# Relational graph network: gated edge messages, then per-relation forward and backward aggregation

A Trainium2 kernel in raw Bass, and a series of changes to it. Each change is traced through the code, then its result is given.

The 100000 edges are cut into `ST` = 196 supertiles of 512, and the 3125 nodes into `NB` = 25 blocks of 128 kept in `acc`. For the per-relation forward pass, Pool gathers projected rows into six `gbuf` slots. The tensor engine multiplies them by one-hot matrices that the Vector engine builds in `compare1`, and `add1` adds the sums into block `lo` of `acc` and, where a window spans more blocks, into `lo + 1` to `hi`. Between these steps the Vector engine also sorts edge keys with `max` and `match_replace`. Semaphores carry the ordering: `s_agg[1]` counts finished products, `s_add[1]` main adds, and `s_xadd[1]` and `s_xagg[1]` the further blocks, with Pool giving `s_add[1]` 1 and `s_agg[1]` 2 at the start.

## The inputs

The reference program's inputs, by name, type and shape:

~~~text
x: float32 [3125, 256]
src: int32 [100000]
dst: int32 [100000]
edge_attr_64: float32 [100000, 64]
edge_type_16: int32 [100000]
L0_gnn_W1: float32 [320, 256]
L0_gnn_b1: float32 [256]
L0_gnn_W2: float32 [256, 256]
L0_gnn_b2: float32 [256]
L0_gnn_Wg: float32 [320, 256]
L0_gnn_bg: float32 [256]
L0_gnn_gamma: float32 [256]
L0_gnn_beta: float32 [256]
L1_gnn_Wf: float32 [16, 256, 256]
L1_gnn_Wb: float32 [16, 256, 256]
L1_gnn_loop_weight: float32 [256, 256]
L1_gnn_forward_bias: float32 [256]
L1_gnn_backward_bias: float32 [256]
L1_gnn_self_bias: float32 [256]
~~~

## The kernel

This version passes the check below. Parts that the changes do not touch are left out, as marked.

~~~python
import concourse.bass as bass
from concourse import mybir
from contextlib import ExitStack
F32 = mybir.dt.float32
F32R = mybir.dt.float32r
I32 = mybir.dt.int32
ALU = mybir.AluOpType
ACT = mybir.ActivationFunctionType
AX = mybir.AxisListType
RMAX = bass.bass_isa.ReduceOp.max
P = 128
NODES, H, DE, RELS = 3125, 256, 64, 16
EDGES = 100000
NB = -(-NODES // P)
NPAD = NB * P
LAST = NODES - (NB - 1) * P
J = 4
SE = J * P
ST = -(-EDGES // SE)
COLS = ST * J
HK = H // P
AW = H + 2
NQ = RELS
EPS = 1e-5
NW = 12
XA = 10
GB = 5
TS = 4
OB = 6
SI = COLS // 8
# ... lines 31 to 34 left out
RG = 4
RI = P // RG
RR = COLS // RG
RP = ST // RG
GS = 4
QS = 24
RS = 12
HS = 6
RF = 6
FB = 3
# ... lines 45 to 48 left out
def gnn_program(nc, x, dst_l, src_l, typ_l, ea_t, W1, b1, W2, b2, Wg, bg, gamma, beta,
                Wrel, Wl, fbias, bbias, sbias, out):
    ptab = nc.dram_tensor("ptab", (NPAD, 2 * H), F32, kind="Internal").ap()
    proj = [nc.dram_tensor(f"proj{d}", (RELS * NPAD, H), F32, kind="Internal").ap() for d in range(2)]
    sorted1 = nc.dram_tensor("sorted1", (P, COLS), F32, kind="Internal").ap()
    sorted2 = nc.dram_tensor("sorted2", (P, COLS), F32, kind="Internal").ap()
    ctx = ExitStack()
    with ctx:
        def sb(name, shape, dt=F32):
            return ctx.enter_context(nc.sbuf_tensor(name, shape, dt))
        def pb(name, shape):
            return ctx.enter_context(nc.psum_tensor(name, shape, F32))
        def sem(name):
            return ctx.enter_context(nc.semaphore(name))
# ... lines 63 to 127 left out
        HALVES = (slice(0, DE), slice(DE, 2 * DE))
# ... lines 129 to 140 left out
        PARTS = ((1, 0), (0, 1), (0, 0))
# ... lines 142 to 225 left out
        def past(s, n):
            return not isinstance(s, int) or s >= n
        def group(g):
            return range(GB * g, GB * (g + 1))
        def turned(k, b):
            bank = (pa[:, 0, 0:H], pa[:, 1, 0:H], pc[:, 2, :])[b % (3 if k else 2)]
            return bank.rearrange("p (k n) -> p k n", k=HK)
        def evacuate(eng, copy, q, b):
            n = b % 5
            eng.wait_ge(s_proj, NB * q + b + 1)
            if b >= 5:
                eng.wait_ge(s_pst[n], 16 * (5 * q + b // 5))
            elif past(q, 1):
                eng.wait_ge(s_pst[n], 16 * 5 * q)
            copy(pstage[n].rearrange("p r f -> p (r f)"), pslots[b % 3]).then_inc(s_pev[n], 1)
        def supertiles(eng):
            yield 0, 0, 0
            yield 1, 1, 0
            with eng.Fori(0, ST // 2 - 1) as i:
                yield 2 * i + 2, 0, i + 1
                yield 2 * i + 3, 1, i + 1
        def windows_of(eng, k, s, n):
            _, words = nc.values_load_multi_w_load_instructions(
                win[k][0:1, bass.ds(s, n)], engines=(eng.engine,), min_val=0, max_val=(1 << 24) - 1,
                skip_runtime_bounds_check_because="the program packs them")
            return [(bounded(eng, w & 31), bounded(eng, (w >> 5) & 31), (w >> 10) & 0x3FFF) for w in words]
        def bounded(eng, v):
            return eng.snap(nc.s_assert_within(v, 0, NB - 1, skip_runtime_bounds_check_because="they are blocks' numbers"))
        def quads(eng):
            for n in range(GS):
                yield n, n, 0
            with eng.Fori(1, ST // GS) as i:
                for n in range(GS):
                    yield GS * i + n, n, i
        def sixteens(eng):
            def sixteen(i):
                for m in range(2 * RF):
                    yield 2 * RF * i + GS + m, (GS + m) % RF, 2 * i + (GS + m) // RF, (GS + m) % (2 * RF)
            for n in range(GS):
                yield n, n, 0, n
            yield from sixteen(0)
            with eng.Fori(1, (ST - GS) // (2 * RF) - 1) as i:
                yield from sixteen(i)
            yield from sixteen((ST - GS) // (2 * RF) - 1)
        def twelves(eng):
            def twelve(i):
                for m in range(RS):
                    yield RS * i + GS + m, (GS + m) % RS, i + (GS + m) // RS
# ... lines 274 to 280 left out
        def _(sp):
# ... lines 282 to 298 left out
            def load_weights(q, par):
                for kk in range(HK):
                    sp.dma_start(wraw[:, par, kk, :, :],
                                 wv[bass.ds(q, 1), :, kk, :, :].rearrange("q p r f -> (q p) r f")).then_inc(s_wrel[par], 16)
            def store_projections(q, d):
                for b in range(NB):
                    n = b % 5
                    sp.wait_ge(s_pev[n], 5 * q + b // 5 + 1)
                    sp.dma_start(pv[d][bass.ds(q - d * (NQ // 2), 1), :, b, :, :].rearrange("q p r f -> (q p) r f"),
                                 pstage[n]).then_inc(s_pst[n], 16)
# ... lines 309 to 317 left out
            load_weights(1, 1)
            sp.wait_ge(s_add[0], ST)
            sp.dma_start(wlraw.rearrange("p (k f) -> p k f", k=HK), Wl.rearrange("(k p) f -> p k f", p=P)).then_inc(s_w2, 16)
            with sp.Fori(0, NQ // 4) as i:
# ... lines 322 to 349 left out
        def _(pool):
# ... lines 351 to 356 left out
            def reduce_windows(k):
                pool.wait_ge(s_wmm[k], 1)
                nc.gpsimd.partition_all_reduce(wall[k].rearrange("p a s -> p (a s)"),
                                               wred.rearrange("p a s -> p (a s)"), P, RMAX).then_inc(s_wall[k], 1)
            pool.sem_inc(s_add[1], 1)
            pool.sem_inc(s_agg[1], 2)
            for k in range(3):
                for c, more in ((s_xoh[k], 0), (s_xagg[k], 0), (s_xadd[k], 1)):
# ... lines 365 to 371 left out
            def gather_nodes(s, n):
                if past(s, 2):
                    pool.wait_ge(s_u, s - 1)
                    pool.wait_ge(s_gsum, s - 1)
                pool.wait_ge(s_plan, s if past(s, 2) else 1)
                pool.sem_inc(s_go, 1)
                for j in range(J):
                    if j == J // 2 and past(s, 3):
                        pool.wait_ge(s_msg, s - 2)
                        pool.sem_inc(s_go, 1)
# ... lines 382 to 384 left out
                    if not isinstance(s, int) or s + 2 < ST:
                        of = s + 2 if isinstance(s, int) else pool.snap(nc.s_assert_within(s + 2, 0, ST - 1, skip_runtime_bounds_check_because="the last are left out"))
                        last = nc.gpsimd.tensor_copy(slot[:, (n + 2) % GS, j:j + 1], src_t[:, bass.ds(J * of + j, 1)])
                        if j == J - 1:
                            last.then_inc(s_plan, 1)
            for n in range(GS):
                gather_nodes(n, n)
            with pool.Fori(1, ST // GS - 1) as i:
                for n in range(GS):
                    gather_nodes(GS * i + n, n)
            for n in range(GS):
                gather_nodes(ST - GS + n, n)
            pool.wait_ge(s_zero[0], 1)
            def copy_index(slots, at, j, rows, s, done):
                s = s if isinstance(s, int) else pool.snap(nc.s_assert_within(s, 0, ST - 1, skip_runtime_bounds_check_because="the last are left out"))
                last = nc.gpsimd.tensor_copy(slots[:, at, j:j + 1], rows[:, bass.ds(J * s + j, 1)])
                if j == J - 1:
                    last.then_inc(done, 1)
            def ends(s, ahead):
                return isinstance(s, int) and s + ahead >= ST
            nc.gpsimd.tensor_copy(gslot[:, 0:RF, :].rearrange("p a j -> p (a j)"), row_src[:, 0:RF * J]).then_inc(s_rows, 1)
            for n in range(5):
                pool.wait_ge(s_pst[n], 16 * 5 * (NQ // 2))
            for s, n, rnd, at in sixteens(pool):
                if past(s, RF):
                    pool.wait_ge(s_agg[1], s - RF + 4)
                    pool.wait_ge(s_rows, s - RF + 2)
                else:
                    pool.wait_ge(s_rows, 1)
                    if s == RF - 1:
                        pool.wait_ge(s_self, NB)
                pool.sem_inc(s_go, 1)
                for j in range(J):
                    pool.indirect_dma_start(gbuf[n][:, j, :], None, proj[0][:, :],
                                            bass.IndirectOffsetOnAxis(ap=gslot[:, at, j:j + 1], axis=0)
                                            ).then_inc(s_gath[1][n], 16)
                    if not ends(s, RF):
                        copy_index(gslot, (at + RF) % (2 * RF), j, row_src, s + RF, s_rows)
            reduce_windows(1)
            nc.gpsimd.tensor_copy(gslot2[:, 0:RS - GS, :].rearrange("p a j -> p (a j)"), row_dst[:, 0:(RS - GS) * J]).then_inc(s_rows2, 1)
            for n in range(5):
                pool.wait_ge(s_pst[n], 16 * 5 * NQ)
            for s, n, rnd in twelves(pool):
                if past(s, RS):
                    pool.wait_ge(s_agg[2], s - RS + 2)
                pool.wait_ge(s_rows2, s - RS + GS + 2 if past(s, RS - GS) else 1)
                pool.sem_inc(s_go, 1)
                for j in range(J):
# ... lines 433 to 435 left out
                    if not ends(s, RS - GS):
                        if j == 0 and past(s, GS):
                            pool.wait_ge(s_gath[2][(n - GS) % RS], 16 * J * (rnd + 1 if n >= GS else rnd))
                        copy_index(gslot2, (n - GS) % RS, j, row_dst, s + RS - GS, s_rows2)
        @block.scalar
        def _(act):
            def sqrt_var(k, g, b0, b1_):
                act.wait_ge(s_var[k], g + 1)
                nc.scalar.activation(rstd[:, b0:b1_], mv[:, b0:b1_, 1], ACT.Sqrt, bias=eps_t[:, 0:1]).then_inc(s_std[k], 1)
            def normalise(k, b, src, func):
                if k == 0 and b in (0, XA):
                    act.wait_ge(s_norm[k], 1 + b // XA)
                elif k == 2 and b % GB == 0:
                    act.wait_ge(s_norm[k], b // GB + 1)
                nc.scalar.activation(acc[:, b, 0:H], src[:, b, 0:H], func, bias=nmr[:, b:b + 1],
                                     scale=rstd[:, b:b + 1]).then_inc(s_h[k], 1)
# ... lines 452 to 464 left out
            def table_high(b):
                act.wait_ge(s_tr[0], b + 1)
                if b >= 2:
                    act.wait_ge(s_tab, b - 1)
                nc.scalar.copy(hTt[:, b % 2, 0, :, :], pa[:, b % 2, 0:H].rearrange("p (k n) -> p k n", k=HK)).then_inc(s_thi, 1)
            act.wait_ge(s_wt, 64)
            nc.scalar.copy(wtops[:, 0, :, :], wtop).then_inc(s_wthi, 1)
            sqrt_var(0, 0, 0, XA)
            normalise(0, 0, res, ACT.Relu)
# ... lines 474 to 480 left out
            def features_high(s, par, pair):
                act.wait_ge(s_ea[par], 16 * (pair + 1))
                if past(s, 2):
                    act.wait_ge(s_u, s - 1)
                    act.wait_ge(s_g, s - 1)
                nc.scalar.copy(eas[:, par, 0, :], ea[:, par, :]).then_inc(s_eah, 1)
            def relu_high(s, par):
                act.wait_ge(s_u, s + 1)
# ... lines 489 to 493 left out
            def gates(s, par):
                act.wait_ge(s_gsum, s + 1)
                nc.scalar.activation(gate[:, par, :, :], gate[:, par, :, :], ACT.Sigmoid).then_inc(s_gate, 1)
            def messages_high(s, par):
                act.wait_ge(s_msg, s + 1)
                if past(s, 2):
                    act.wait_ge(s_add[0], s - 1)
                nc.scalar.copy(msg[:, par, 0, :, :], gate[:, par, :, :]).then_inc(s_mhi, 1)
            def l0_quad(r, first=False, last=False):
                for u in range(GS):
                    if not (last and u == GS - 1):
                        features_high(GS * r + u + 1, 1 - u % 2, 2 * r + (u + 1) // 2)
                    relu_high(GS * r + u, u % 2)
# ... lines 507 to 516 left out
            def transposed_high(b):
                act.wait_ge(s_tr[1], b + 1)
                nc.scalar.copy(hT[:, 0, :, b * P:(b + 1) * P], turned(1, b)).then_inc(s_hhi, 1)
            def relations(i, next_i):
                for u in range(2):
                    if next_i is True or u == 0:
                        weights_high(2 * i + u + 1, 1 - u, i + u)
                    for b in range(NB):
                        evacuate(act, nc.scalar.copy, 2 * i + u, b)
            def weights_high(q, par, half):
                act.wait_ge(s_wrel[par], 16 * HK * (half + 1))
                if past(q, 2):
                    act.wait_ge(s_proj, NB * (q - 1))
                nc.scalar.copy(wsp[:, par, 0, :, :].rearrange("p k f -> p (k f)"),
                               wraw[:, par, :, :, :].rearrange("p k r f -> p (k r f)")).then_inc(s_whi, 1)
            def node_group(g):
                if g < NB // GB:
                    sqrt_var(1, g, GB * g, GB * (g + 1))
                if g == 0:
                    weights_high(0, 0, 0)
                for n in range(GB + 1):
                    if 1 <= g <= NB // GB and n < GB:
                        normalise(2, group(g - 1)[n], res, ACT.Relu)
                    if g >= 2 and n < GB:
                        evacuate(act, nc.scalar.copy, 0, group(g - 2)[n])
                    if 1 <= g <= NB // GB and n >= 1:
                        transposed_high(group(g - 1)[n - 1])
                if g < NB // GB:
                    sqrt_var(2, g, GB * g, GB * (g + 1))
                elif g == NB // GB:
                    weights_high(1, 1, 0)
            for g in range(NB // GB + 2):
                node_group(g)
            weights_high(2, 0, 1)
            for b in range(NB):
                evacuate(act, nc.scalar.copy, 1, b)
            with act.Fori(1, NQ // 4) as i:
                relations(i, True)
            with act.Fori(NQ // 4, NQ // 2 - 1) as i:
                relations(i, True)
            relations(NQ // 2 - 1, False)
            for b in range(NB):
                act.wait_ge(s_mean, b + 1)
                nc.scalar.copy(acc[:, b, :], iota[:, 0:1].to_broadcast([P, AW])).then_inc(s_zero[1], 1)
        @block.tensor
        def _(pe):
            def transposes(k, b):
                pe.wait_ge(s_h[2 * k], b + 1)
                buffers = 3 if k else 2
                if b >= buffers:
                    pe.wait_ge(s_hT[k], b - buffers + 1)
# ... lines 568 to 570 left out
            def table(b):
# ... lines 572 to 574 left out
                for n, (a, c) in enumerate(PARTS):
                    for kk in range(HK):
                        last = nc.tensor.matmul(pu[:, b % 2, :], hTt[:, b % 2, a, kk, :], wtops[:, c, kk, :],
                                                start=(n == kk == 0), stop=(n == 2 and kk == HK - 1))
                last.then_inc(s_tab, 1)
            def own(b):
                if b >= 2:
                    pe.wait_ge(s_selfadd, b - 1)
                for n, (a, c) in enumerate(PARTS):
                    for kk in range(HK):
                        last = nc.tensor.matmul(pa[:, b % 2, 0:H], hT[:, a, kk, b * P:(b + 1) * P], w2s[:, c, kk, :],
                                                start=(n == kk == 0), stop=(n == 2 and kk == HK - 1))
                last.then_inc(s_self, 1)
            pe.wait_ge(s_memset, 1)
# ... lines 589 to 596 left out
            def core_bias(s):
                if past(s, 1):
                    pe.wait_ge(s_msg, s)
                for h, half in enumerate(HALVES):
                    nc.tensor.matmul(pc[:, 2 * h:2 * h + 2, :], ones_k[half, :], bias_k[half, 0:1, :].to_broadcast([DE, 2, H]),
                                     start=True, stop=False)
            def edge_products(s, par, pair):
# ... lines 604 to 606 left out
                for jj in range(2):
                    for n, (a, c) in enumerate(PARTS):
                        for h, half in enumerate(HALVES):
                            last = nc.tensor.matmul(pg[:, 2 * h + jj, :], eas[half, par, a, jj * P:(jj + 1) * P],
                                                    wbs[half, c, H:2 * H], start=(jj == n == 0), stop=(jj == 1 and n == 2))
                last.then_inc(s_g, 1)
                if past(s, 1):
                    pe.wait_ge(s_ulo, s)
                for kk in range(HK):
                    for n, (a, c) in enumerate(PARTS):
                        for h, half in enumerate(HALVES):
                            nc.tensor.matmul(pu[:, h, kk * SE // 2:(kk + 1) * SE // 2], wbs[half, c, kk * P:(kk + 1) * P],
                                             eas[half, par, a, :], start=(kk == n == 0), stop=False)
                if past(s, 2):
                    core_bias(s - 1)
                pe.wait_ge(s_gath[0][par], 16 * J * (pair + 1))
                for kk in range(HK):
                    for j in range(J):
                        at = kk * SE // 2 + j % 2 * P
                        last = nc.tensor.matmul(pu[:, j // 2, at:at + P], pbuf[:, par, j, kk * P:(kk + 1) * P],
                                                ident[:, :], is_transpose=True, start=False, stop=(kk == 1 and j % 2 == 1))
                last.then_inc(s_u, 1)
            def core(s, par):
# ... lines 630 to 644 left out
            def counted(par):
                return [msg_all[:, par, 0, :, :], msg[:, par, 1, :, :]]
            def sum_messages(s, par, w):
# ... lines 648 to 650 left out
                if past(s, 2):
                    pe.wait_ge(s_add[0], s - 1)
                pe.wait_ge(s_xadd[0], wx + lo + 1)
                products(pa[:, par, :], onehot0[:, par, :, :], counted(par)).then_inc(s_agg[0], 1)
            def sum_messages_further(par, w):
                lo, hi, wx = w
# ... lines 657 to 661 left out
            def sum_projections(s, n, rnd, w):
# ... lines 663 to 665 left out
                if past(s, FB):
                    pe.wait_ge(s_add[1], s - FB + 2)
                products(sums1[n % FB], onehot1[n], [gbuf[n]]).then_inc(s_agg[1], 1)
                with pe.If(hi > lo):
                    with pe.Fori(lo + 1, hi + 1) as b:
# ... lines 671 to 673 left out
            def sum_backward(s, n, rnd, w):
                lo, hi, wx = w
                def products2(out, keys):
                    for j in range(J):
                        last = nc.tensor.matmul(out[:, 0:AW], keys[:, j, :], raw2[:, n, j, :], start=(j == 0), stop=(j == J - 1))
                    return last
                pe.wait_ge(s_oh[2], s + 1)
                pe.wait_ge(s_gath[2][n], 16 * J * (rnd + 1))
                if past(s, 3):
                    pe.wait_ge(s_add[2], s - 2)
                for c in range(2):
                    last = products2(pair_sums[n % 3][:, c, :], onehot2[n % HS][:, :, c * P:(c + 1) * P])
                last.then_inc(s_agg[2], 1)
                with pe.If(hi > lo + 1):
                    with pe.Fori(lo + 2, hi + 1) as b:
# ... lines 689 to 728 left out
            def forward_relations(i):
                for u in range(2):
                    pe.wait_ge(s_wlo, 2 * i + u + 1)
                    for b in range(NB):
                        project(2 * i + u, u, b, 0)
# ... lines 734 to 772 left out
        def _(dve):
            n_link = [0]
            def link(ins):
                n_link[0] += 1
                ins.then_inc(s_dve, 1)
                dve.wait_ge(s_dve, n_link[0])
# ... lines 779 to 785 left out
            def ln_scales(k, g, b0, b1_):
                dve.wait_ge(s_std[k], g + 1)
                link(nc.vector.reciprocal(rstd[:, b0:b1_], rstd[:, b0:b1_]))
                nc.vector.scalar_tensor_tensor(out=nmr[:, b0:b1_], in0=mv[:, b0:b1_, 0], scalar=-1.0, in1=rstd[:, b0:b1_],
                                               op0=ALU.mult, op1=ALU.mult).then_inc(s_norm[k], 1)
# ... lines 791 to 800 left out
            def add_own(b):
                dve.wait_ge(s_self, b + 1)
                last = nc.vector.scalar_tensor_tensor(out=res[:, b, :], in0=pa[:, b % 2, 0:H], scalar=2.0,
                                                      in1=res[:, b, :], op0=ALU.mult, op1=ALU.add)
                last.then_inc(s_selfadd, 1)
            def window_extremes(k, blk):
                v = blk.rearrange("p (s j) -> p s j", j=J)
                nc.vector.tensor_reduce(wred[:, 0, :], v, AX.X, ALU.max)
                link(nc.vector.tensor_reduce(wred[:, 1, :], v, AX.X, ALU.min))
                nc.vector.tensor_scalar(wred[:, 1, :], wred[:, 1, :], -1.0, None, ALU.mult).then_inc(s_wmm[k], 1)
# ... lines 811 to 829 left out
            def split(parts, raw):
                link(nc.vector.tensor_copy(parts[0], raw))
                nc.vector.tensor_tensor(parts[1], raw, parts[0], ALU.subtract)
            def split_row(parts, raw, row=0):
                link(nc.vector.tensor_copy(parts, raw))
                link(nc.vector.tensor_tensor(raw, raw, parts, ALU.subtract))
                link(nc.vector.tensor_scalar(parts, parts, ident[row:row + 2, row:row + 1], None, ALU.mult))
                link(nc.vector.scalar_tensor_tensor(out=parts, in0=raw, scalar=ident[row:row + 2, row + 1:row + 2], in1=parts,
                                                    op0=ALU.mult, op1=ALU.add))
            def store_table(b):
                dve.wait_ge(s_tab, b + 1)
                if b >= TS:
                    dve.wait_ge(s_tabst[b % TS], 16 * (b // TS))
                nc.vector.tensor_tensor(tstage[:, b % TS, :], pu[:, b % 2, :], brow[:, :], ALU.add).then_inc(s_tabc, 1)
# ... lines 844 to 852 left out
            def edge_tables():
                nc.vector.tensor_copy(src_f[:, :], src_t[:, :])
                link(nc.vector.tensor_copy(scr[1], typ_i))
                link(nc.vector.tensor_scalar(scr[1], scr[1], float(NPAD), None, ALU.mult))
            def edge_rows():
                nc.vector.tensor_tensor(row_src[:, :], scr[1], src_f[:, :], ALU.add)
                link(nc.vector.tensor_tensor(row_dst[:, :], scr[1], dst_f[:, :], ALU.add))
            def edge_keys():
                link(nc.vector.tensor_scalar(key_i, src_t[:, :], 4096, 16, ALU.bitwise_or, ALU.logical_shift_left))
                link(nc.vector.tensor_tensor(key_i, key_i, row_dst[:, :], ALU.bitwise_or))
# ... lines 863 to 893 left out
            def add_gathered(s, par, pair):
                dve.wait_ge(s_g, s + 1)
                dve.wait_ge(s_gath[0][par], 16 * J * (pair + 1))
                if past(s, 2):
                    dve.wait_ge(s_mlo, s - 1)
                nc.vector.tensor_tensor(gate[:, par, :, :], pg[:, :, :], pbuf[:, par, :, H:2 * H], ALU.add).then_inc(s_gsum, 1)
            def features_low(s, par):
                dve.wait_ge(s_eah, s + 1)
                nc.vector.tensor_tensor(eas[:, par, 1, :], ea[:, par, :], eas[:, par, 0, :], ALU.subtract).then_inc(s_eal, 1)
            def relu_low(s, par):
                dve.wait_ge(s_relu, s + 1)
                nc.vector.scalar_tensor_tensor(out=uT[:, par, 1, :, :, :].rearrange("p h k e -> p h (k e)"), in0=pu[:, :, :], scalar=0.0,
                                               in1=uT[:, par, 0, :, :, :].rearrange("p h k e -> p h (k e)"),
                                               op0=ALU.max, op1=ALU.subtract).then_inc(s_ulo, 1)
            def one_hot(s, par, w):
                lo, hi, wx = w
                if past(s, 2):
                    dve.wait_ge(s_agg[0], s - 1)
                compare(par, lo, s).then_inc(s_oh[0], 1)
            def compare(at, b, s):
                return match_nodes(onehot0[:, at, :, :], iota[:, :], b, s, dst_f)
            def compare1(s, n, w):
                lo, hi, wx = w
                if past(s, GS):
                    dve.wait_ge(s_agg[1], s - RF + 3)
                match_nodes(onehot1[n], iota_p[:, 0:P], lo, s, dst_f).then_inc(s_oh[1], 1)
            def further1(b, s):
                match_nodes(further_onehot1, iota_p[:, 0:P], b, s, dst_f).then_inc(s_xoh[1], 1)
            def match_nodes(out, numbers, b, s, keys):
                _, _, width = out.shape
                return nc.vector.scalar_tensor_tensor(out=out, in0=numbers.unsqueeze(1).to_broadcast([P, J, width]), scalar=base[:, bass.ds(b, 1)],
                                                      in1=keys[:, bass.ds(J * s, J)].unsqueeze(2).to_broadcast([P, J, width]),
                                                      op0=ALU.add, op1=ALU.is_equal)
            def messages(s, par):
                dve.wait_ge(s_core, s + 1)
                dve.wait_ge(s_gate, s + 1)
                nc.vector.tensor_tensor(gate[:, par, :, :], gate[:, par, :, :], pc[:, :, :], ALU.mult).then_inc(s_msg, 1)
            def messages_low(s, par):
                dve.wait_ge(s_mhi, s + 1)
                if past(s, 2):
                    dve.wait_ge(s_add[0], s - 1)
                nc.vector.tensor_tensor(msg[:, par, 1, :, :], gate[:, par, :, :], msg[:, par, 0, :, :],
                                        ALU.subtract).then_inc(s_mlo, 1)
            def add1(s, n, w):
                lo, hi, wx = w
                def add_block(b):
                    dve.wait_ge(s_add[1], s + 2)
                    dve.wait_ge(s_xadd[1], wx + b)
                    dve.wait_ge(s_xagg[1], wx + b)
                    t = acc[:, bass.ds(b, 1), 0:H].rearrange("p o f -> p (o f)")
                    nc.vector.tensor_tensor(t, t, further_sums[:, 0:H], ALU.add).then_inc(s_xadd[1], 1)
                with dve.If(hi > lo):
                    further1(bounded(dve, lo + 1), s)
                dve.wait_ge(s_xadd[1], wx + lo + 1)
                dve.wait_ge(s_add[1], s + 1)
                dve.wait_ge(s_agg[1], s + 3)
                t = acc[:, bass.ds(lo, 1), 0:H].rearrange("p o f -> p (o f)")
                nc.vector.tensor_tensor(t, t, sums1[n % FB], ALU.add).then_inc(s_add[1], 1)
                with dve.If(hi > lo):
                    with dve.If(hi > lo + 1):
                        with dve.Fori(lo + 2, hi + 1) as b:
                            add_block(b - 1)
                            further1(b, s)
                    add_block(hi)
            def compare2(s, n, w):
                lo, hi, wx = w
                if past(s, HS):
                    dve.wait_ge(s_agg[2], s - HS + 1)
                match_nodes(onehot2[n], iota_p, lo, s, src_f).then_inc(s_oh[2], 1)
            def add2(s, n, w):
# ... lines 964 to 966 left out
                if past(s, 1):
                    dve.wait_ge(s_add[2], s)
                dve.wait_ge(s_agg[2], s + 1)
                t = acc[:, bass.ds(first, 2), :]
                nc.vector.tensor_tensor(t, t, pair_sums[n % 3][:, :, 0:AW], ALU.add).then_inc(s_add[2], 1)
                with dve.If(hi > lo + 1):
                    with dve.Fori(lo + 2, hi + 1) as b:
                        dve.wait_ge(s_xadd[2], wx + b)
                        match_nodes(further_onehot, iota_p[:, 0:P], b, s, src_f).then_inc(s_xoh[2], 1)
                        dve.wait_ge(s_add[2], s + 1)
                        dve.wait_ge(s_xagg[2], wx + b)
                        t = acc[:, bass.ds(b, 1), :].rearrange("p o f -> p (o f)")
                        nc.vector.tensor_tensor(t, t, further_sums[:, 0:AW], ALU.add).then_inc(s_xadd[2], 1)
            def add_first(s, par, w):
                lo, hi, wx = w
                dve.wait_ge(s_xadd[0], wx + lo + 1)
                if past(s, 1):
                    dve.wait_ge(s_add[0], s)
                dve.wait_ge(s_agg[0], s + 1)
                t = acc[:, bass.ds(lo, 1), 0:AW].rearrange("p o f -> p (o f)")
                nc.vector.tensor_tensor(t, t, pa[:, par, 0:AW], ALU.add).then_inc(s_add[0], 1)
                with dve.If(hi > lo):
                    compare(2, bounded(dve, lo + 1), s).then_inc(s_xoh[0], 1)
            def add_further(s, par, w):
                lo, hi, wx = w
                def add_block(b):
                    dve.wait_ge(s_add[0], s + 1)
                    dve.wait_ge(s_xadd[0], wx + b)
                    dve.wait_ge(s_xagg[0], wx + b)
                    t = acc[:, bass.ds(b, 1), 0:AW].rearrange("p o f -> p (o f)")
                    nc.vector.tensor_tensor(t, t, pa[:, 1 - par, 0:AW], ALU.add).then_inc(s_xadd[0], 1)
                with dve.If(hi > lo):
                    with dve.If(hi > lo + 1):
                        with dve.Fori(lo + 2, hi + 1) as b:
                            add_block(b - 1)
                            compare(2, b, s).then_inc(s_xoh[0], 1)
                    add_block(hi)
            def add_beta(b0, b1_):
                part = res[:, b0:b1_, :]
                link(nc.vector.tensor_tensor(part, part, beta_b[:, :].unsqueeze(1).to_broadcast([P, b1_ - b0, H]), ALU.add))
# ... lines 1007 to 1051 left out
            dve.wait_ge(s_xadd[0], w[2][2] + w[2][1] + 1)
            dve.wait_ge(s_add[0], ST)
            def inverse_degrees():
                link(nc.vector.tensor_scalar(inv[:, :], acc[:, :, H], 1.0, None, ALU.max))
                link(nc.vector.reciprocal(inv[:, :], inv[:, :]))
            def weights_low(q, par):
                dve.wait_ge(s_whi, q + 1)
                nc.vector.tensor_tensor(wsp[:, par, 1, :, :].rearrange("p k f -> p (k f)"),
                                        wraw[:, par, :, :, :].rearrange("p k r f -> p (k r f)"),
                                        wsp[:, par, 0, :, :].rearrange("p k f -> p (k f)"), ALU.subtract).then_inc(s_wlo, 1)
            def centre(g):
                dve.wait_ge(s_var[1], g + 1)
                for b in group(g):
                    last = nc.vector.scalar_tensor_tensor(out=acc[:, b, 0:H], in0=acc[:, b, 0:H], scalar=mv[:, b, 0:1],
                                                          in1=gamma_b[:, :], op0=ALU.subtract, op1=ALU.mult)
                link(last)
            def residual(g):
                dve.wait_ge(s_std[1], g + 1)
                link(nc.vector.reciprocal(rstd[:, GB * g:GB * (g + 1)], rstd[:, GB * g:GB * (g + 1)]))
                for b in group(g):
                    last = nc.vector.scalar_tensor_tensor(out=res[:, b, :], in0=acc[:, b, 0:H], scalar=rstd[:, b:b + 1],
                                                          in1=res[:, b, :], op0=ALU.mult, op1=ALU.add)
                last.then_inc(s_x1, 1)
            for g in range(NB // GB + 1):
                if g < NB // GB:
                    ln_statistics(1, acc, GB * g, GB * (g + 1))
                if g == 1:
                    weights_low(0, 0)
                if g >= 1:
                    ln_scales(2, g - 1, GB * (g - 1), GB * g)
                if g < NB // GB:
                    centre(g)
                    residual(g)
                else:
                    dve.wait_ge(s_w2, 16)
                    split([w2s[:, c, :, :].rearrange("p k f -> p (k f)") for c in range(2)], wlraw)
                    nc.vector.memset(ones_c[:, :], 1.0).then_inc(s_split, 1)
                if g >= 1:
                    for b in group(g - 1):
                        evacuate_hT(1, b)
                if g < NB // GB:
                    dve.wait_ge(s_x1, g + 1)
                    ln_statistics(2, res, GB * g, GB * (g + 1))
            weights_low(1, 1)
            dve.wait_ge(s_hT[1], NB)
# ... lines 1097 to 1106 left out
            def sort_step(before, c):
                if not isinstance(before, int) or before > 0:
                    dve.wait_ge(s_sort, before)
                    dve.sem_inc(s_step, 1)
                top = tops[:, 8 * c:8 * c + 8]
                nc.vector.max(out=top, in_=key[:, :]).then_inc(s_sort, 1)
                dve.wait_ge(s_sort, before + 1)
                dve.sem_inc(s_step, 1)
                nc.vector.match_replace(out=key[:, :], in_to_replace=top, in_values=key[:, :], imm_value=0.0).then_inc(s_sort, 1)
            def keep_sorted(before, it, n):
                if not isinstance(it, int):
                    it = dve.snap(nc.s_assert_within(it, 0, SI - n, skip_runtime_bounds_check_because="the callers see to it"))
                dve.wait_ge(s_sort, before)
                nc.vector.tensor_copy(srt[:, bass.ds(8 * it, 8 * n)], tops[:, 0:8 * n]).then_inc(s_sort, 1)
            def sort_relation(q):
                before = (2 * S1 + 1) * q
                for n in range(S1):
                    sort_step(before + 2 * n, n)
                keep_sorted(before + 2 * S1, S1 * q, S1)
            def forward_relations(i):
                for u in range(2):
                    weights_low(2 * i + u + 1, 1 - u)
                    sort_relation(2 * i + u)
            def sort_rest():
                rest = SI - S1 * (NQ // 2)
                before = T1 - 2 * rest - 1
                for n in range(rest):
                    sort_step(before + 2 * n, n)
                keep_sorted(before + 2 * rest, SI - rest, rest)
            def sort_region(i, u, m):
                before = T1 + (SI + 2) * i + (2 * S2 + 1) * u
                steps = S2 - u
                if u == m == 0:
                    dve.wait_ge(s_in1, 16 * RG)
                for c in range(m, steps if m == QS - 1 else m + 1):
                    sort_step(before + 2 * c, c)
                if m == QS - 1:
                    keep_sorted(before + 2 * steps, SI // 2 * i + S2 * u, steps)
            weights_low(2, 0)
            for q in range(2):
                sort_relation(q)
            with dve.Fori(1, NQ // 4) as i:
                forward_relations(i)
            sort_rest()
            def order_by_source():
                dve.wait_ge(s_back, 16 * RG * (P // RI))
                key_i, blk_i = key[:, :].bitcast(I32), src_blk.bitcast(I32)
                link(nc.vector.tensor_scalar(row_dst[:, :], key_i, 16, 4095, ALU.logical_shift_right, ALU.bitwise_and))
                link(nc.vector.tensor_copy(src_f[:, :], row_dst[:, :]))
                link(nc.vector.tensor_scalar(blk_i, key_i, 23, 31, ALU.logical_shift_right, ALU.bitwise_and))
                link(nc.vector.tensor_copy(src_blk, blk_i))
                link(nc.vector.tensor_scalar(row_dst[:, :], key_i, 65535, None, ALU.bitwise_and))
                window_extremes(1, src_blk)
            def block_of(t, b):
                return t[:, bass.ds(b, 1), 0:H].rearrange("p o f -> p (o f)")
            def mean(b, done):
                nc.vector.scalar_tensor_tensor(out=res[:, b, :], in0=acc[:, b, 0:H], scalar=inv[:, b:b + 1],
                                               in1=res[:, b, :], op0=ALU.mult, op1=ALU.add).then_inc(done, 1)
            def forward_bias(b):
                return nc.vector.scalar_tensor_tensor(out=res[:, b, :], in0=fbias_p, scalar=some[:, b:b + 1],
                                                      in1=res[:, b, :], op0=ALU.mult, op1=ALU.add)
            def backward_mean():
                inverse_degrees()
                for b in range(NB):
                    mean(b, s_final)
            for b in range(NB):
                add_own(b)
            dve.wait_ge(s_selfadd, NB)
            for n, w in enumerate(windows_of(dve, 0, 0, GS)):
                compare1(n, n, w)
            with dve.Fori(0, NQ // 4) as i:
                with dve.If(i > NQ // 4 - 2):
                    order_by_source()
                for u in range(2):
                    q = 2 * i + NQ // 2 + u
                    for m in range(QS):
                        s = 2 * QS * i + GS + QS * u + m
                        if m % GS == 0:
                            w = windows_of(dve, 0, 2 * QS * i + QS * u + m, 2 * GS)
                        compare1(s, (GS + QS * u + m) % RF, w[m % GS + GS])
                        add1(2 * QS * i + QS * u + m, (QS * u + m) % RF, w[m % GS])
                        with dve.If(i < 2):
                            sort_region(i, u, m)
                        if m == 1 and u == 0:
                            weights_low(q + 1, 1)
                        elif m == 1:
                            with dve.If(i < NQ // 4 - 1):
                                weights_low(q + 1, 0)
            w = windows_of(dve, 0, ST - GS, GS)
            for n in range(GS - 1):
                add1(ST - GS + n, (ST - GS + n) % RF, w[n])
            w = w[-1]
            windows(1)
            dve.wait_ge(s_win[1], 1)
            for n in range(5):
                dve.wait_ge(s_pst[n], 16 * 5 * NQ)
            for n, w2 in enumerate(windows_of(dve, 1, 0, 2)):
                compare2(n, n, w2)
            add1(ST - 1, (ST - 1) % RF, w)
            dve.wait_ge(s_xadd[1], w[2] + w[1] + 1)
            dve.wait_ge(s_add[1], ST + 1)
            for b in range(NB):
                mean(b, s_mean)
            dve.wait_ge(s_mean, NB)
            for b in range(NB):
                last = forward_bias(b)
            link(last)
            nc.vector.memset(raw2[:, :, :, H:AW], 1.0).then_inc(s_ones, 1)
            dve.wait_ge(s_zero[1], NB)
            def backward(s0, n0, w, ahead):
                for m in range(len(w)):
                    if m + 4 < len(w):
                        compare2(s0 + m + 4, (n0 + m + 4) % HS, w[m + 4])
                    if m < len(w) - ahead:
                        add2(s0 + m, (n0 + m) % HS, w[m])
            for n, w2 in enumerate(windows_of(dve, 1, 2, 2)):
                compare2(n + 2, n + 2, w2)
            backward(0, 0, windows_of(dve, 1, 0, 2 * GS), GS)
            with dve.Fori(0, (ST - GS) // HS - 1) as i:
                backward(HS * i + GS, GS, windows_of(dve, 1, HS * i + GS, HS + GS), GS)
            w = windows_of(dve, 1, ST - HS, HS)
            backward(ST - HS, GS, w, 0)
            w = w[-1]
            dve.wait_ge(s_xadd[2], w[2] + w[1] + 1)
            dve.wait_ge(s_add[2], ST)
            backward_mean()
_INS = ['x', 'dst_l', 'src_l', 'typ_l', 'ea_t', 'W1', 'b1', 'W2', 'b2', 'Wg', 'bg', 'gamma', 'beta',
        'Wrel', 'Wl', 'fbias', 'bbias', 'sbias']
def kernel(**inputs):
# ... lines 1236 to 1238 left out
    def order(a, fill):
        a = np.asarray(a)
        full = np.full((ST * SE,) + a.shape[1:], fill, a.dtype)
        full[:EDGES] = a
        return full.reshape((ST, P, J) + a.shape[1:])
# ... lines 1244 to 1258 left out
    for name in _INS:
        a = np.ascontiguousarray(named[name])
        arrays["in_" + name] = a
        args.append(nc.dram_tensor("in_" + name, a.shape, mybir.dt.from_np(a.dtype), kind="ExternalInput").ap())
    args.append(nc.dram_tensor("out_0", (NODES, H), F32, kind="ExternalOutput").ap())
# ... lines 1264 to 1267 left out
~~~

## The check

Each version is built for the chip and then run in the instruction-level simulator with its race detector on. The run must end, and the outputs must be finite and agree with the reference within bounds. A version can fail by a data race (a PSUM bank conflict among them), a semaphore race, a deadlock, NaN or inf, wrong values, a read of memory that it has not written, or a refusal by the build. The simulator fills memory that was never written with NaN and refuses most reads of bytes that still belong to an earlier tile.

## Change 1, to the kernel above

~~~diff
--- before.py
+++ after.py
@@ -937,7 +937,7 @@
             def add1(s, n, w):
                 lo, hi, wx = w
                 def add_block(b):
-                    dve.wait_ge(s_add[1], s + 2)
+                    dve.wait_ge(s_add[1], s + 1)
                     dve.wait_ge(s_xadd[1], wx + b)
                     dve.wait_ge(s_xagg[1], wx + b)
                     t = acc[:, bass.ds(b, 1), 0:H].rearrange("p o f -> p (o f)")
@@ -1133,14 +1133,14 @@
                 for n in range(rest):
                     sort_step(before + 2 * n, n)
                 keep_sorted(before + 2 * rest, SI - rest, rest)
-            def sort_region(i, u, m):
+            def sort_region(i, u, half):
                 before = T1 + (SI + 2) * i + (2 * S2 + 1) * u
                 steps = S2 - u
-                if u == m == 0:
+                if u == half == 0:
                     dve.wait_ge(s_in1, 16 * RG)
-                for c in range(m, steps if m == QS - 1 else m + 1):
+                for c in range(2 * half, steps if half == QS // 2 - 1 else 2 * half + 2):
                     sort_step(before + 2 * c, c)
-                if m == QS - 1:
+                if half == QS // 2 - 1:
                     keep_sorted(before + 2 * steps, SI // 2 * i + S2 * u, steps)
             weights_low(2, 0)
             for q in range(2):
@@ -1183,10 +1183,11 @@
                         s = 2 * QS * i + GS + QS * u + m
                         if m % GS == 0:
                             w = windows_of(dve, 0, 2 * QS * i + QS * u + m, 2 * GS)
+                        if m % 2 == 1:
+                            with dve.If(i < 2):
+                                sort_region(i, u, m // 2)
                         compare1(s, (GS + QS * u + m) % RF, w[m % GS + GS])
                         add1(2 * QS * i + QS * u + m, (QS * u + m) % RF, w[m % GS])
-                        with dve.If(i < 2):
-                            sort_region(i, u, m)
                         if m == 1 and u == 0:
                             weights_low(q + 1, 1)
                         elif m == 1:
~~~

The change lowers `add_block`'s `s_add[1]` wait in `add1` from `s + 2` to `s + 1`, and runs `sort_region` in pairs of steps, at odd `m`, ahead of `compare1`. Two things are to be checked: whether every `add_block` write to `acc` stays ordered against other adds to that block, and whether `sort_region` still issues each step once, with matching `s_sort` counts and no circular wait.

`pool.sem_inc(s_add[1], 1)` starts the count at 1 and each main add in `add1` adds 1, so s + 1 means that the main adds of supertiles 0 to s - 1 have landed. The main add of s writes block `lo`; `add_block` writes only `lo + 1` to `hi`, so the one add still in flight touches other columns of `acc`. `dve.wait_ge(s_xadd[1], wx + b)` rises by one per block, as the further adds do, so these land one by one. The next main add waits for s + 2, and for `s_xadd[1]` at its own wx + lo + 1, the count that the earlier further adds leave.

Odd `m` from 1 to 23 gives `half` 0 to 11. Halves 0 to 10 issue c = 0 to 21, and half 11 issues 22 to `steps - 1`. The stride `SI + 2` = 100 fits S2 = 25: 25 and 24 steps of two counts, plus one per `keep_sorted`, make 51 + 49. Step c ends at before + 2c + 2, where the next waits. The `s_in1` wait still stands between `add1` at m = 0 and `compare1` at m = 1. Apart from that, every step waits only on `s_sort` increments issued earlier on its own queue, so no new circle forms.

Verdict: it passes the check.

Result: the version passed the check.

## Change 2, on top of change 1

~~~diff
--- before.py
+++ after.py
@@ -407,7 +407,7 @@
                 pool.wait_ge(s_pst[n], 16 * 5 * (NQ // 2))
             for s, n, rnd, at in sixteens(pool):
                 if past(s, RF):
-                    pool.wait_ge(s_agg[1], s - RF + 4)
+                    pool.wait_ge(s_agg[1], s - RF + 2)
                     pool.wait_ge(s_rows, s - RF + 2)
                 else:
                     pool.wait_ge(s_rows, 1)
@@ -937,7 +937,7 @@
             def add1(s, n, w):
                 lo, hi, wx = w
                 def add_block(b):
-                    dve.wait_ge(s_add[1], s + 1)
+                    dve.wait_ge(s_add[1], s + 2)
                     dve.wait_ge(s_xadd[1], wx + b)
                     dve.wait_ge(s_xagg[1], wx + b)
                     t = acc[:, bass.ds(b, 1), 0:H].rearrange("p o f -> p (o f)")
~~~

The change lowers the wait on `s_agg[1]` before the gathers into `gbuf` from `s - RF + 4` to `s - RF + 2`, and raises `add_block`'s `s_add[1]` wait to `s + 2`. Two things are to be checked: whether `s_add[1]` reaches `s + 2` before any `add_block` depends on it, and whether all products reading `gbuf[n]` for supertile `s - RF` have finished before the gather overwrites it.

`s_add[1]` holds 1 from `pool.sem_inc(s_add[1], 1)` and gains 1 per main add, so supertile s's own add brings it to s + 2. That add stands ahead of `add_block` on the same queue and waits for `s_add[1]` at s + 1, `s_agg[1]` at s + 3 and `s_xadd[1]` at wx + lo + 1, none of which needs an `add_block` of supertile s. The raised wait is reachable.

`pool.sem_inc(s_agg[1], 2)` starts the other count at 2, and `sum_projections` adds 1 per supertile, so the main products of supertile s - RF are finished at s - RF + 3; its further products, which also read `gbuf[n]`, come after that increment. The new wait is one short even of the main products. At s = 6 it asks for 2, which Pool itself supplied before any product.

The remaining wait, `s_rows` at 2, counts Pool's index copies: the bulk copy and those made during supertile 0. So the gather of supertile 6 goes into `gbuf[0]` with no wait covering supertile 0's gather into that slot, neither its completion on `s_gath[1][0]` nor the products that read it. The Trainium skill's DMA page says that transfers sharing a queue are not ordered in their writes. The two writes of `gbuf[0]` race.

Verdict: it fails with a data race.

Result: the version failed with a data race.

~~~text
RaceCondition: Single-core race (core 0)
WRITE(fa) without proper synchronization with prior op WRITE(fa) that updates s_gath1_0 to 16, but this WRITE only waited on s_gath1_0 >= 0. Both are SDMA packets (numbered per (queue, engine) ring, over the whole run, in the order their producers registered them): prior is packets on SWDGE queue 0 (qPoolDynamic) engines 0,1,2,3,4,5,6,7,8,9,10,11,12,13,14,15 (#784 on engine 0); current is packets on SWDGE queue 0 (qPoolDynamic) engines 0,1,2,3,4,5,6,7,8,9,10,11,12,13,14,15 (#808 on engine 0): same ring (engine 0), but no packet from #784 up to (not including) #808 carries DMB or WB, and a bit  [cut]
[cut]
~~~

## Change 3, on top of change 1

~~~diff
--- before.py
+++ after.py
@@ -937,7 +937,7 @@
             def add1(s, n, w):
                 lo, hi, wx = w
                 def add_block(b):
-                    dve.wait_ge(s_add[1], s + 1)
+                    dve.wait_ge(s_add[1], s + 2)
                     dve.wait_ge(s_xadd[1], wx + b)
                     dve.wait_ge(s_xagg[1], wx + b)
                     t = acc[:, bass.ds(b, 1), 0:H].rearrange("p o f -> p (o f)")
@@ -1187,7 +1187,7 @@
                             with dve.If(i < 2):
                                 sort_region(i, u, m // 2)
                         compare1(s, (GS + QS * u + m) % RF, w[m % GS + GS])
-                        add1(2 * QS * i + QS * u + m, (QS * u + m) % RF, w[m % GS])
+                        add1(s - GS, (QS * u + m) % RF, w[m % GS])
                         if m == 1 and u == 0:
                             weights_low(q + 1, 1)
                         elif m == 1:
@@ -1205,7 +1205,7 @@
                 compare2(n, n, w2)
             add1(ST - 1, (ST - 1) % RF, w)
             dve.wait_ge(s_xadd[1], w[2] + w[1] + 1)
-            dve.wait_ge(s_add[1], ST + 1)
+            dve.wait_ge(s_add[1], ST)
             for b in range(NB):
                 mean(b, s_mean)
             dve.wait_ge(s_mean, NB)
~~~

The change passes `s - GS` to `add1` in the loop, raises `add_block`'s `s_add[1]` wait to `s + 2`, and lowers the wait before `mean` to `ST`. Two things are to be checked: whether `s - GS` names the same supertile as the old expression, and whether `s_add[1]` at `ST`, counting Pool's initial increment, means the last `add1` write to `acc` has landed before `mean` reads it.

`s` in the loop is `2 * QS * i + GS + QS * u + m`, and taking off `GS` = 4 leaves `2 * QS * i + QS * u + m`, the index passed until now. With that index as `add1`'s own `s`, the main add carries the count from s + 1 to s + 2, so `add_block`'s wait is met by the add ahead of it.

Pool puts 1 into `s_add[1]` and 196 supertiles add 1 each, so the final count is 197. `dve.wait_ge(s_add[1], ST)` asks for 196, which supertile 194 supplies; the main add of supertile 195 is not covered. The `s_xadd[1]` wait counts further adds only. For a last window with `hi == lo` it is wx + lo + 1, which that main add had itself waited for, and no `add_block` runs. With `hi > lo`, the wait for s + 2 in `add_block` would cover the main add, so the race needs a last window of one block; that supertile holds 160 of the 100000 edges.

`mean` then reads all 25 blocks of `acc`, `lo` among them. The Trainium skill's VectorE page says that the drain alone does not make a same-engine read after a write safe. It finds one intervening Vector instruction enough, so by that finding a chip is exposed only where `lo` is 0, but the check's detector asks for the semaphore. The read of `acc` races.

Verdict: it fails with a data race.

Result: the version failed with a data race.

~~~text
RaceCondition: Single-core race (core 0)
READ(acc) without proper synchronization with prior op WRITE(acc) which is DVE instruction #2675, but this READ is only synchronized with DVE instructions through #2672.
Prior Instruction I-19250 : DVE TensorTensor out=[dt.float32@acc_set:R[DVE_tmp_19255][[6450, 128], [1, 256]]] in=[dt.float32@acc_set:R[DVE_tmp_19255][[6450, 128], [1, 256]], dt.float32@pa_set:[[1024, 128], [1, 256]]] op=AluOpType.add  update:S[s_add1]++1
[cut]
~~~
